# Moving part of the solo kernel's squares from ScalarE to GpSimd, dropping the input scale on x, and regrouping VectorE's sums and weighted updates

A Trainium2 kernel in raw Bass, reviewed for correctness before it was run.

## The reference

~~~python
import numpy as np
import jax
import jax.numpy as jnp
def _softmax(x, axis=-1):
    return jax.nn.softmax(x, axis=axis)
def _gelu(x):
    return jax.nn.gelu(x, approximate=True)
def _silu(x):
    return jax.nn.silu(x)
def _sigmoid(x):
    return jax.nn.sigmoid(x)
def _layernorm(x, axis=-1, eps=1e-05):
    m = jnp.mean(x, axis=axis, keepdims=True)
    v = jnp.var(x, axis=axis, keepdims=True)
    return (x - m) / jnp.sqrt(v + eps)
def _scatter_add(tgt, idx, src, axis=0):
    return tgt.at[idx].add(src)
def _segment_sum(src, seg, n):
    return jax.ops.segment_sum(src, seg, n)
kernel_name = 'mk_adj_resnorm_d2_adj_r2_0a8c50'
def setup_inputs(seed: int=0):
    np.random.seed(seed)
    _w = jnp.asarray
    def _rec_inputs():
        import jax
        import jax.numpy as jnp
        _gk = jax.random.key(seed)
        x = -0.0003482 + 1 * jax.random.normal(jax.random.fold_in(_gk, 1), (8, 1024, 512), jnp.float32)
        _a = jax.random.bernoulli(jax.random.fold_in(_gk, 2), 0.00390625, (8, 1024, 1024))
        _a = jnp.logical_or(_a, jnp.swapaxes(_a, -1, -2))
        _a = jnp.logical_or(_a, jnp.eye(1024, dtype=bool))
        _af = _a.astype(jnp.float32)
        _af = _af * jax.random.uniform(jax.random.fold_in(_gk, 3), (8, 1024, 1024), jnp.float32, 0.05, 0.999837)
        adj = _af
        return (x, adj)
    x, adj = _rec_inputs()
    def _L0_gnn_setup():
        import jax, jax.numpy as jnp
        import numpy as np
        B, K, D = (256, 36, 512)
        N_KERNELS = 4
        OUT_DIM = 512
        OUT_PER_KERNEL = OUT_DIM // N_KERNELS
        key = jax.random.key(seed)
        k1, k2, k3, k4, k5 = jax.random.split(key, 5)
        neighbourhood_features = jax.random.normal(k1, (B, K, D), dtype=jnp.float32)
        region_relation_weights = jax.random.uniform(k2, (B, K, K), dtype=jnp.float32)
        mean_relation = jax.random.uniform(k3, (N_KERNELS,), dtype=jnp.float32)
        precision_relation = jax.random.uniform(k4, (N_KERNELS,), dtype=jnp.float32)
        bound = 1.0 / np.sqrt(D)
        W = jax.random.uniform(k5, (N_KERNELS, OUT_PER_KERNEL, D), dtype=jnp.float32, minval=-bound, maxval=bound)
        return {'neighbourhood_features': neighbourhood_features, 'region_relation_weights': region_relation_weights, 'mean_relation': mean_relation, 'precision_relation': precision_relation, 'W': W}
    _L0_gnn_all = _L0_gnn_setup()
    _L0_gnn_in = {k: v for k, v in _L0_gnn_all.items() if k in ('mean_relation', 'precision_relation', 'W')}
    del _L0_gnn_all
    def _L1_gnn_setup():
        import jax, jax.numpy as jnp
        import numpy as np
        B, N, H, E = (64, 256, 512, 4)
        BN_EPS = 1e-05
        key = jax.random.key(seed)
        ks = jax.random.split(key, 6)
        x = jax.random.normal(ks[0], (B, N, H), dtype=jnp.float32)
        adj = jax.random.uniform(ks[1], (B, N, N), dtype=jnp.float32)
        stdv = 1.0 / np.sqrt(H)
        expert_w = jax.random.uniform(ks[2], (E, H, H), minval=-stdv, maxval=stdv, dtype=jnp.float32)
        r_std = 1.0 / np.sqrt(H)
        router_w = jax.random.uniform(ks[3], (H, E), minval=-r_std, maxval=r_std, dtype=jnp.float32)
        router_b = jax.random.uniform(ks[4], (E,), minval=-r_std, maxval=r_std, dtype=jnp.float32)
        bn_gamma = jnp.ones((E, H), dtype=jnp.float32)
        bn_beta = jnp.zeros((E, H), dtype=jnp.float32)
        return {'x': x, 'adj': adj, 'router_w': router_w, 'router_b': router_b, 'expert_w': expert_w, 'bn_gamma': bn_gamma, 'bn_beta': bn_beta}
    _L1_gnn_all = _L1_gnn_setup()
    _L1_gnn_in = {k: v for k, v in _L1_gnn_all.items() if k in ('router_w', 'router_b', 'expert_w', 'bn_gamma', 'bn_beta')}
    del _L1_gnn_all
    return {'x': x, 'adj': adj, 'L0_gnn_mean_relation': _L0_gnn_in['mean_relation'], 'L0_gnn_precision_relation': _L0_gnn_in['precision_relation'], 'L0_gnn_W': _L0_gnn_in['W'], 'L1_gnn_router_w': _L1_gnn_in['router_w'], 'L1_gnn_router_b': _L1_gnn_in['router_b'], 'L1_gnn_expert_w': _L1_gnn_in['expert_w'], 'L1_gnn_bn_gamma': _L1_gnn_in['bn_gamma'], 'L1_gnn_bn_beta': _L1_gnn_in['bn_beta']}
def reference(x, adj, L0_gnn_mean_relation, L0_gnn_precision_relation, L0_gnn_W, L1_gnn_router_w, L1_gnn_router_b, L1_gnn_expert_w, L1_gnn_bn_gamma, L1_gnn_bn_beta):
    import jax
    import jax.numpy as jnp
    def _L0_gnn_ref(neighbourhood_features, region_relation_weights, mean_relation, precision_relation, W):
        import jax, jax.numpy as jnp
        import numpy as np
        B, K, D = (256, 36, 512)
        N_KERNELS = 4
        OUT_DIM = 512
        OUT_PER_KERNEL = OUT_DIM // N_KERNELS
        b, k, d = neighbourhood_features.shape
        diff = (region_relation_weights[..., None] - mean_relation) ** 2
        w = jnp.exp(-0.5 * diff / (1e-14 + precision_relation ** 2))
        w = w / jnp.sum(w, axis=-1, keepdims=True)
        ws = jnp.sum(w, axis=2)
        weighted = ws[..., None] * neighbourhood_features[:, :, None, :]
        out = jnp.einsum('bknd,nod->bkno', weighted, W)
        return out.reshape(b, k, -1)
    def _L1_gnn_ref(x, adj, router_w, router_b, expert_w, bn_gamma, bn_beta):
        import jax, jax.numpy as jnp
        import numpy as np
        B, N, H, E = (64, 256, 512, 4)
        BN_EPS = 1e-05
        scores = x.mean(axis=1) @ router_w + router_b
        top1 = jnp.argmax(scores, axis=-1)
        n_exp = expert_w.shape[0]
        W = expert_w[top1]
        support = jnp.einsum('bnh,bhk->bnk', x, W)
        out = jnp.einsum('bnm,bmk->bnk', adj, support)
        s = jax.ops.segment_sum(out.sum(axis=1), top1, num_segments=n_exp)
        ss = jax.ops.segment_sum((out * out).sum(axis=1), top1, num_segments=n_exp)
        cnt = jax.ops.segment_sum(jnp.ones_like(top1, dtype=out.dtype), top1, num_segments=n_exp) * out.shape[1]
        cnt = jnp.maximum(cnt, 1.0)[:, None]
        mean = s / cnt
        var = ss / cnt - mean * mean
        m = mean[top1][:, None, :]
        inv = jax.lax.rsqrt(var[top1][:, None, :] + BN_EPS)
        y = (out - m) * inv * bn_gamma[top1][:, None, :] + bn_beta[top1][:, None, :]
        return jax.nn.relu(y)
    x = _layernorm(x + _L0_gnn_ref(x, adj, L0_gnn_mean_relation, L0_gnn_precision_relation, L0_gnn_W), axis=-1)
    x = _layernorm(x + _L1_gnn_ref(x, adj, L1_gnn_router_w, L1_gnn_router_b, L1_gnn_expert_w, L1_gnn_bn_gamma, L1_gnn_bn_beta), axis=-1)
    return x
_drawn_inputs = setup_inputs
def setup_inputs(seed=0):
    import zlib
    import numpy as np
    out = dict(_drawn_inputs(seed))
    spreads = {'L1_gnn_bn_gamma': (1.0, 0.2), 'L1_gnn_bn_beta': (0.0, 0.1)}
    factors = {}
    for name, (base, spread) in spreads.items():
        noise = np.random.default_rng([zlib.crc32(name.encode()), seed]).standard_normal(out[name].shape)
        drawn = base * np.exp(spread * noise) if base else spread * noise
        out[name] = jnp.asarray(drawn.astype(out[name].dtype))
    for name, factor in factors.items():
        out[name] = (out[name] * factor).astype(out[name].dtype)
    return out
~~~

## The kernel before

This version passed the check below.

Parts that the change does not touch are left out, as marked.

~~~python
from contextlib import ExitStack
import concourse.bass as bass
from concourse import mybir
ALU = mybir.AluOpType
ACT = mybir.ActivationFunctionType
F32 = mybir.dt.float32
F16 = mybir.dt.float16
I32 = mybir.dt.int32
AX_X = mybir.AxisListType.X
P = 128
LN_EPS = 1e-5
BN_EPS = 1e-5
SUM_SCALE = 2.0 ** 60
X_SCALE = 2.0 ** 4
W0_SCALE = 2.0 ** 8
ADJ_SCALE = 2.0 ** 10
X1_SCALE = 2.0 ** 8
OUT_EPS = LN_EPS * X1_SCALE ** 2
Z_SCALE = 2.0
W_SCALE = 2.0 ** 8
SOLO = 2
OTHERS = (0, 1, 3)
COLUMN = {0: 0, 1: 1, 3: 2, 2: 3}
ADJ_RING = 3
X_RING = 10
RING = 6
Z_LAG = 9
O_LAG = 13
def wait(eng, sem, value):
    if value > 0:
        eng.wait_ge(sem, value)
def gnn_program(nc, x, adj, mean_rel, prec_rel, w0, router_w, router_b, expert_w, gamma, beta, x1_spill,
                out_spill, w_planes, out):
    NB, NR, D = x.shape
    NK = mean_rel.shape[0]
    E = expert_w.shape[0]
    T = NR // P
    C = D // P
    G = 4
    HALF = NR // 2
    TILES = NB * T
    KW = D // NK
    LAST = TILES + O_LAG + 2
    KEPT = TILES - O_LAG - 1
    assert KEPT == TILES - 2 * T + 2
    assert T == 8 and C == 4 and NK == 4 and HALF == 512 and KW == P and E == 4
    with ExitStack() as ctx:
        def sb(name, shape, dt=F32):
            return ctx.enter_context(nc.sbuf_tensor(name, shape, dt))
        def sem(name):
            return ctx.enter_context(nc.semaphore(name))
        def sems(name, n):
            return [sem(f"{name}{i}") for i in range(n)]
        adj_in = sb("adj_in", [P, ADJ_RING, NR])
        x_in = sb("x_in", [P, X_RING, D])
        adjT = sb("adjT", [P, 2, 2, T, NR], F16)
        x1p = sb("x1p", [P, 2, 2, T, D], F16)
        w_sel = sb("w_sel", [P, 2, C, D], F16)
        w0T = sb("w0T", [P, 2, C, D], F16)
        x_turn = sb("x_turn", [P, 2, 2, 2, C, P], F16)
        adj_cut = sb("adj_cut", [P, 2, 2, NR], F16)
        wgt = sb("wgt", [P, 2, NK - 1, NR])
        zT = sb("zT", [P, 2, 2, C, HALF], F16)
# ... lines 64 to 103 left out
        ps_t = ctx.enter_context(nc.psum_tensor("ps_t", [P, 2, 512], F32))
        ps_z = ctx.enter_context(nc.psum_tensor("ps_z", [P, 2, 512], F32))
        ps_h = ctx.enter_context(nc.psum_tensor("ps_h", [P, 2, 512], F32))
        ps_o = ctx.enter_context(nc.psum_tensor("ps_o", [P, 512], F32))
        ps_s = ctx.enter_context(nc.psum_tensor("ps_s", [P, 512], F32))
        tot = ps_t[:].rearrange("p a n -> p (a n)")
        sc, sc_place = ps_s[0:1, 16:16 + E], ps_s[0:1, 24:24 + E]
        adj_landed, x_landed = sems("adj_landed", ADJ_RING), sems("x_landed", X_RING)
        adj_turned, x_turned = sems("adj_turned", 2), sems("x_turned", 2)
        x1_stored, o_stored = sems("x1_stored", X_RING // 2), sems("o_stored", 2)
        w_landed, w0_landed = sem("w_landed"), sem("w0_landed")
        experts_landed, planes_stored = sems("experts_landed", E), sem("planes_stored")
        gauss_landed, router_landed, bn_landed = sem("gauss_landed"), sem("router_landed"), sem("bn_landed")
        pe_h, pe_z, pe_o = (sem(f"pe_{k}") for k in ("h", "z", "o"))
        pe_mean, pe_score, pe_w0, pe_hot, pe_back = (sem(f"pe_{k}") for k in ("mean", "score", "w0", "hot", "back"))
        act_sq, act_w, act_solo = (sem(f"act_{k}") for k in ("sq", "w", "solo"))
        act_ln, act_rec, act_z, act_o = (sem(f"act_{k}") for k in ("ln", "rec", "z", "o"))
        act_w0 = sem("act_w0")
        act_bn, act_affine, act_ssq, act_out = (sem(f"act_{k}") for k in ("bn", "affine", "ssq", "out"))
        pool_small, pool_out, pool_affine = (sem(f"pool_{k}") for k in ("small", "out", "affine"))
        act_lnv, act_std = sem("act_lnv"), sem("act_std")
        dve_nmr, dve_out, dve_affine, dve_as = sem("dve_nmr"), sem("dve_out"), sem("dve_affine"), sem("dve_as")
        dve_tot, dve_ws, dve_rest, dve_y, dve_stat, dve_mv = (
            sem(f"dve_{k}") for k in ("tot", "ws", "rest", "y", "stat", "mv"))
        dve_z, dve_ostat, dve_omv, dve_sumT = (sem(f"dve_{k}") for k in ("z", "ostat", "omv", "sumT"))
        dve_routing, dve_route = sem("dve_routing"), sem("dve_route")
        pool_alpha, pool_gauss = sem("pool_alpha"), sem("pool_gauss")
        dve_w0, dve_wlo, dve_bn = sem("dve_w0"), sem("dve_wlo"), sem("dve_bn")
        dve_y2, dve_stat2, dve_mv2 = (sem(f"dve_{k}") for k in ("y2", "stat2", "mv2"))
        act_whi, pool_const, pool_nmr = sem("act_whi"), sem("pool_const"), sem("pool_nmr")
        pool_half, pool_var, pool_rstd = sem("pool_half"), sem("pool_var"), sem("pool_rstd")
        pool_as, pool_ah, pool_al = (sem(f"pool_{k}") for k in ("as", "ah", "al"))
        pool_xs, pool_xh, pool_xl = (sem(f"pool_{k}") for k in ("xs", "xh", "xl"))
        pool_neg, pool_x1, pool_1h, pool_1l = (sem(f"pool_{k}") for k in ("neg", "x1", "1h", "1l"))
        o_back, x1_back, y_stored = (sems(name, RING) for name in ("o_back", "x1_back", "y_stored"))
        xT, x_cut = x_turn[:, 0], x_turn[:, 1]
        def flat(tensor, names):
            return tensor.rearrange(f"p {names} -> p ({names})")
        PART = T * D // 2
        wgt_flat = flat(wgt[:], "a k n")
        adjT_flat = flat(adjT[:], "a h t n").bitcast(F32)
        x1p_flat = flat(x1p[:], "a h t n").bitcast(F32)
        zT_flat = flat(zT[:], "a h c n").bitcast(F32)
        def part(whole, i, at=0):
            return whole[:, at + i * PART:at + (i + 1) * PART]
        def parts(whole, i):
            return [part(whole, i), part(whole, i + 1)]
        r_mv = adj_in[:, 2, 0:8 * T].rearrange("p (i t s) -> p i t s", i=4, s=2)
        r_neg, r_std, r_nmr, r_lnv = (adj_in[:, 2, k * 4 * T:(k + 1) * 4 * T].rearrange("p (i t) -> p i t", i=4) for k in (2, 3, 4, 5))
        FIRST_KEPT = (TILES - T) % X_RING
        assert FIRST_KEPT + G == X_RING
# ... lines 155 to 160 left out
        y_areas = [None,
                   parts(adjT_flat, 0),
                   parts(x1p_flat, 0),
                   [part(flat(adj_in[:], "a n"), 0), part(x1p_flat, 2)],
                   parts(adjT_flat, 6),
                   parts(zT_flat, 0)]
# ... lines 167 to 191 left out
        END_ROWS = NB * T - G
# ... lines 193 to 196 left out
        BY_POOL = (2, 5)
        DVE_COLS, ACT_COLS, POOL_COLS = slice(0, 2 * P), slice(2 * P, HALF), slice(HALF, NR)
# ... lines 199 to 208 left out
        FLUSH = TILES - T + Z_LAG
# ... lines 210 to 233 left out
        BN_VAR, BN_DONE, BN_ALL = 16, 21, 23
        block = ctx.enter_context(nc.Block())
        @block.sync
        def _(sp):
# ... lines 238 to 240 left out
            def load_adj(m):
                wait(sp, act_solo, m - ADJ_RING + 1)
                sp.dma_start(adj_in[:, m % ADJ_RING, :], adj_tiles[m]).then_inc(adj_landed[m % ADJ_RING], 16)
            def load_x(m):
                if m >= X_RING:
# ... lines 246 to 249 left out
            def turn_adj(m):
# ... lines 251 to 253 left out
                if t == 0:
                    wait(sp, pe_z, (b - 2) * T + G)
                if t == G:
                    wait(sp, pe_z, (b - 2) * T + T)
                sp.wait_ge(pool_al, m + 1)
                sp.dma_start_transpose(adjT[:, b % 2, :, :, t * P:(t + 1) * P].rearrange("p h t n -> p (h t) n"),
                                       flat(adj_cut[:, m % 2], "h n")).then_inc(adj_turned[m % 2], 16)
            def turn_x(m):
                wait(sp, pe_h, m - 1)
                sp.wait_ge(pool_xl, m + 1)
                sp.dma_start_transpose(xT[:, m % 2].rearrange("p h c n -> p (h c) n"),
                                       flat(x_cut[:, m % 2], "h c n")).then_inc(x_turned[m % 2], 16)
# ... lines 266 to 268 left out
            def fetch_o(n):
                i, b = n % RING, batch_of(n)
                if n == 1:
                    sp.wait_ge(dve_ws, NK * (TILES - 1))
                    for k in range(2):
                        sp.wait_ge(o_stored[k], KEPT // 2 * 16)
# ... lines 275 to 295 left out
            def store_y(n):
                for g in range(2):
# ... lines 298 to 306 left out
                    else:
                        sp.wait_ge(pool_out, n * T + (g + 1) * G - (G if n == NB - 1 else 0))
                    sp.dma_start(dst, y_buf[n][g]).then_inc(y_stored[n % RING], 16)
            def fetch_x1(n):
# ... lines 311 to 321 left out
                for g in range(2):
# ... lines 323 to 325 left out
                    sp.dma_start(y_buf[n][g], src).then_inc(x1_back[i], 16)
            sp.dma_start(two_var[:], prec_rel.rearrange("(o k) -> o k", o=1).broadcast_to([P, NK])).then_inc(gauss_landed, 16)
            load_adj(0)
            load_x(0)
# ... lines 330 to 339 left out
            for n in range(LAST):
# ... lines 341 to 350 left out
                if (u + 1) % T == 0 and 0 <= u + 1 < TILES:
# ... lines 352 to 357 left out
                    sp.wait_ge(dve_route, m + 1)
                    wait(sp, pe_o, u + 1)
                    if m == 0:
                        sp.wait_ge(planes_stored, 16 * E)
# ... lines 362 to 396 left out
            for i in range(RING):
                sp.wait_ge(y_stored[i], len(range(i, NB, RING)) * 32 + (16 if i == (NB - 1) % RING else 0))
        @block.gpsimd
        def _(pool):
            g = nc.gpsimd
            def cut_adj(m):
                tile, cut = adj_in[:, m % ADJ_RING, :], adj_cut[:, m % 2]
                pool.wait_ge(adj_landed[m % ADJ_RING], 16 * (m // ADJ_RING + 1))
                if m == 0:
                    pool.wait_ge(dve_as, 1)
                else:
                    g.tensor_scalar(tile, tile, ADJ_SCALE, 1.0, ALU.mult, ALU.mult).then_inc(pool_as, 1)
                    pool.wait_ge(pool_as, m)
                wait(pool, adj_turned[m % 2], 16 * (m // 2))
                g.tensor_scalar(cut[:, 0, :], tile, 1.0, 1.0, ALU.mult, ALU.mult).then_inc(pool_ah, 1)
                pool.wait_ge(pool_ah, m + 1)
                g.tensor_tensor(cut[:, 1, :], tile, cut[:, 0, :], ALU.subtract).then_inc(pool_al, 1)
            def cut_x(m):
                tile, cut = x_in[:, m % X_RING, :], x_cut[:, m % 2].rearrange("p h c n -> p h (c n)")
                pool.wait_ge(x_landed[m % X_RING], 16 * (m // X_RING + 1))
                g.tensor_scalar(tile, tile, X_SCALE, 1.0, ALU.mult, ALU.mult).then_inc(pool_xs, 1)
                pool.wait_ge(pool_xs, m + 1)
                wait(pool, x_turned[m % 2], 16 * (m // 2))
                g.tensor_scalar(cut[:, 0, :], tile, 1.0, 1.0, ALU.mult, ALU.mult).then_inc(pool_xh, 1)
                pool.wait_ge(pool_xh, m + 1)
                g.tensor_tensor(cut[:, 1, :], tile, cut[:, 0, :], ALU.subtract).then_inc(pool_xl, 1)
            def norm_pair(p):
                pool.wait_ge(pool_half, 1)
                pool.wait_ge(dve_mv, 2 * p + 2)
                g.tensor_scalar(rstd[:, p % 2, :], y_mv[:, p % 2, :, 1], X1_SCALE ** -2, LN_EPS * (X_SCALE / X1_SCALE) ** 2,
                                ALU.mult, ALU.add).then_inc(pool_var, 1)
                pool.wait_ge(pool_var, p + 1)
                g.tensor_tensor(rstd[:, p % 2, :], rstd[:, p % 2, :], minus_half[:, 0:2], ALU.pow).then_inc(pool_rstd, 1)
                g.tensor_scalar(neg_mean[:, p % 2, :], y_mv[:, p % 2, :, 0], -1.0, 1.0, ALU.mult, ALU.mult).then_inc(pool_neg, 1)
                pool.wait_ge(pool_neg, p + 1)
                pool.wait_ge(pool_rstd, p + 1)
                for m in (2 * p, 2 * p + 1):
                    b, t = m // T, m % T
                    row = x_in[:, m % X_RING, :]
                    g.tensor_scalar(row, row, neg_mean[:, p % 2, m % 2:m % 2 + 1], rstd[:, p % 2, m % 2:m % 2 + 1],
                                    ALU.add, ALU.mult).then_inc(pool_x1, 1)
                    pool.wait_ge(pool_x1, m + 1)
                    if t == 0:
                        wait(pool, pe_z, (b - 1) * T)
                        if b == 1:
                            pool.wait_ge(planes_stored, 16 * E)
                    g.tensor_scalar(x1p[:, b % 2, 0, t, :], row, 1.0, 1.0, ALU.mult, ALU.mult).then_inc(pool_1h, 1)
                    pool.wait_ge(pool_1h, m + 1)
# ... lines 445 to 452 left out
            pool.wait_ge(pool_half, 1)
            g.tensor_tensor(two_var[:], two_var[:], two_var[:], ALU.mult).then_inc(pool_alpha, 1)
            pool.wait_ge(pool_alpha, 1)
            g.tensor_scalar(two_var[:], two_var[:], 1e-14, 2.0, ALU.add, ALU.mult).then_inc(pool_alpha, 1)
            pool.wait_ge(pool_alpha, 2)
            g.tensor_tensor(root[:], two_var[:], minus_half[:, 0:NK], ALU.pow).then_inc(pool_alpha, 1)
            g.tensor_scalar(neg_mu[:], neg_mu[:], -1.0, 1.0, ALU.mult, ALU.mult).then_inc(pool_alpha, 1)
            pool.wait_ge(pool_alpha, 4)
            g.tensor_scalar(spread_of[:], root[:], 1.0 / ADJ_SCALE, 1.0, ALU.mult, ALU.mult).then_inc(pool_gauss, 1)
            g.tensor_tensor(neg_mu[:], neg_mu[:], root[:], ALU.mult).then_inc(pool_gauss, 1)
            cut_adj(0)
            cut_x(0)
            cut_x(1)
            for n in range(TILES + 4):
                if n + 1 < TILES:
                    cut_adj(n + 1)
                if n + 2 < TILES:
                    cut_x(n + 2)
                if n % 2 == 1 and 0 <= n - 3 < TILES:
                    norm_pair((n - 3) // 2)
            smalls = [0]
            def minus_mean(n, first, last):
                at, even, odd = n % 4, slice(first, last, 2), slice(first + 1, last, 2)
                pool.wait_ge(dve_mv2, even_rows(n * T + last))
                g.tensor_scalar(r_neg[:, at, even], r_mv[:, at, even, 0], -1.0, 1.0, ALU.mult, ALU.mult).then_inc(pool_small, 1)
                pool.wait_ge(dve_y2, n * T + last)
                g.tensor_scalar(r_neg[:, at, odd], r_mv[:, at, odd, 0], -1.0 / D, 1.0, ALU.mult, ALU.mult).then_inc(pool_small, 1)
                smalls[0] += 2
                pool.wait_ge(pool_small, smalls[0])
            def minus_mean_over_std(n, first, last):
                at, rows = n % 4, slice(first, last)
                g.tensor_tensor(r_nmr[:, at, rows], r_neg[:, at, rows], r_std[:, at, rows], ALU.mult).then_inc(pool_nmr, 1)
            def norm_rows(n, rows):
                for t in rows:
                    row = y_row(n, t)
                    g.tensor_scalar(row, row, r_neg[:, n % 4, t:t + 1], r_std[:, n % 4, t:t + 1],
                                    ALU.add, ALU.mult).then_inc(pool_out, 1)
            def affine(n, columns):
                i, b = n % RING, batch_of(n)
                for k in range(C):
                    g.tensor_scalar(o_chunk(i, k)[:, columns], o_chunk(i, k)[:, columns], b_sb[:, b, k:k + 1],
                                    b_sb[:, b, C + k:C + k + 1], ALU.mult, ALU.add).then_inc(pool_affine, 1)
            pool.wait_ge(act_o, TILES)
            pool.wait_ge(dve_affine, C)
            affine(0, POOL_COLS)
            pool.wait_ge(dve_bn, BN_ALL)
            pool.wait_ge(*landed_o(BY_POOL[0]))
            affine(BY_POOL[0], slice(0, NR))
            for n in range(NB):
                if n == 2:
                    pool.wait_ge(*landed_o(BY_POOL[1]))
                    affine(BY_POOL[1], slice(0, NR))
                if n in (0, NB - 1):
                    minus_mean(n, 0, G)
                    pool.wait_ge(act_std, std_group(n, 0))
                    norm_rows(n, range(0, G))
                if n == 0:
                    minus_mean(n, G, T)
                    pool.wait_ge(act_std, std_group(n, 1))
                    norm_rows(n, range(G, T))
                if 0 < n < NB - 1:
                    minus_mean(n, 0, T)
                    pool.wait_ge(act_std, std_group(n, 1))
                    if n == NB - 2:
                        minus_mean_over_std(n, G, T)
                    norm_rows(n, range(0, G if n == NB - 2 else T))
        @block.scalar
        def _(act):
            s = nc.scalar
            act.dma_start(neg_mu[:], mean_rel.rearrange("(o k) -> o k", o=1).broadcast_to([P, NK])).then_inc(gauss_landed, 16)
            s.preload_act_table_set("natural_log_exp_and_others")
            spread = [act.alloc_register(f"spread{k}") for k in range(NK)]
            def load_spread(k):
                act.reg_load(spread[k], spread_of[0:1, k:k + 1].bitcast(I32))
            def square(n, k, to):
                s.activation(to, adj_in[:, n % ADJ_RING, :], ACT.Square, bias=neg_mu[:, k:k + 1],
                             scale=spread[k]).then_inc(act_sq, 1)
            def weigh_others(n):
                act.wait_ge(act_sq, NK * n + NK - 1)
                w = flat(wgt[:, n % 2], "k n")
                s.activation(w, w, ACT.Exp, scale=-1.0).then_inc(act_w, 1)
            def weigh_solo(n):
                act.wait_ge(act_sq, NK * n + NK)
                wait(act, dve_ws, NK * n - 1)
                s.activation(tot, adj_in[:, n % ADJ_RING, :], ACT.Exp, scale=-1.0).then_inc(act_solo, 1)
            def sum_reciprocal(m):
                act.wait_ge(dve_tot, 3 * m + 3)
                s.activation(tot, tot, ACT.Ln, scale=SUM_SCALE).then_inc(act_ln, 1)
                act.wait_ge(act_ln, m + 1)
                s.activation(tot, tot, ACT.Exp, scale=-1.0).then_inc(act_rec, 1)
            def take_z(units):
                for u in units:
                    half, k = u % T // G, u % G
                    act.wait_ge(pe_z, u + 1)
                    if k == 0:
                        wait(act, pe_o, u - G)
                    if u == 0:
                        act.wait_ge(planes_stored, 16 * E)
                    s.activation(zT[:, 0, half, k, :], ps_z[:, u % 2, :], ACT.Copy,
                                 scale=Z_SCALE / (ADJ_SCALE * X1_SCALE)).then_inc(act_z, 1)
            def take_o(n):
                for u in o_units(n):
                    k = u % G
                    act.wait_ge(pe_o, u + 1)
                    if u >= KEPT:
                        act.wait_ge(dve_ws, NK * (TILES if u // T == NB - 1 else TILES - 1))
                        for j in range(2):
                            act.wait_ge(adj_turned[j], 16 * TILES // 2)
                    else:
                        wait(act, o_stored[k % 2], u // 2 * 16)
                        wait(act, dve_ostat, u - 1)
                    if u == TILES - 1:
                        act.wait_ge(dve_ostat, TILES)
                    s.activation(out_unit(u), ps_out(u), ACT.Copy).then_inc(act_o, 1)
            for n in range(LAST):
                if n < TILES:
                    wait(act, pool_as, n)
                    wait(act, dve_ws, NK * (n - 1))
                    if n == 1:
                        act.wait_ge(pe_w0, C)
                    if n == 0:
                        act.wait_ge(dve_as, 1)
                        act.wait_ge(pool_gauss, 2)
                    for j, k in enumerate(OTHERS):
                        if n == 0:
                            load_spread(k)
                        square(n, k, wgt[:, n % 2, j, :])
                if 1 <= n <= 2 * E:
                    e, part_ = expert_half(n - 1)
                    act.wait_ge(experts_landed[e], 16)
                    s.activation(planes(e)[:, 0, part_], expert_in(e)[:, part_], ACT.Copy, scale=W_SCALE).then_inc(act_whi, 1)
                if z_taken_first(n - 1):
                    take_z(z_halves(n - 1)[0])
                take_o(n - 1)
                if not z_taken_first(n - 1):
                    take_z(z_halves(n - 1)[0])
                if n < TILES:
                    act.wait_ge(pool_al, n + 1)
                    if n == 0:
                        load_spread(SOLO)
                    square(n, SOLO, adj_in[:, n % ADJ_RING, :])
                if 0 <= n - 1 < TILES:
                    sum_reciprocal(n - 1)
                if n < TILES:
                    weigh_others(n)
                    take_z(z_halves(n - 1)[1])
                    weigh_solo(n)
                if n == 0:
                    for c in range(C):
                        act.wait_ge(pe_w0, c + 1)
                        s.activation(w0T[:, 0, c, :], w0_banks[c], ACT.Copy, scale=W0_SCALE).then_inc(act_w0, 1)
            act.wait_ge(dve_bn, BN_VAR)
            s.activation(e_lnv[:], e_sq[:], ACT.Ln, bias=eps_bn).then_inc(act_bn, 1)
            act.wait_ge(act_bn, 1)
            s.activation(e_sb[:, :, 0:C], e_lnv[:], ACT.Exp, scale=-0.5).then_inc(act_bn, 1)
            act.wait_ge(dve_bn, BN_DONE)
            def affine(n, chunks):
                i, b = n % RING, batch_of(n)
                if n == 1:
# ... lines 612 to 614 left out
                if n > 0:
                    act.wait_ge(*landed_o(n))
                columns = ACT_COLS if n == 0 else slice(0, NR)
                for k in chunks:
                    s.activation(o_chunk(i, k)[:, columns], o_chunk(i, k)[:, columns], ACT.Identity,
                                 bias=b_sb[:, b, C + k:C + k + 1], scale=b_sb[:, b, k:k + 1]).then_inc(act_affine, 1)
            def odd_squares(n, h):
                for t in (h * G + 1, h * G + 3):
                    k = n * G + t // 2
                    act.wait_ge(dve_y2, n * T + t + 1)
                    wait(act, act_ssq, k - 1)
                    s.activation(ps_z[:, k % 2, :], y_row(n, t), ACT.Square, bias=r_mv[:, n % 4, t, 0:1],
                                 scale=-float(D), accum_out=r_mv[:, n % 4, t, 1:2]).then_inc(act_ssq, 1)
            def norm(n, rows):
                for t in rows:
                    row = y_row(n, t)
                    s.activation(row, row, ACT.Identity, bias=r_nmr[:, n % 4, t:t + 1],
                                 scale=r_std[:, n % 4, t:t + 1]).then_inc(act_out, 1)
            lns = [0]
            def inverse_std(n, first, last):
                at = n % 4
                groups = [(slice(first, last), 1.0)]
# ... lines 637 to 640 left out
                for rows, scale in groups:
                    s.activation(r_lnv[:, at, rows], r_mv[:, at, rows, 1], ACT.Ln, bias=eps_out, scale=scale).then_inc(act_lnv, 1)
                lns[0] += len(groups)
                act.wait_ge(act_lnv, lns[0])
                s.activation(r_std[:, at, first:last], r_lnv[:, at, first:last], ACT.Exp, scale=-0.5).then_inc(act_std, 1)
            affine(0, range(C))
            affine(1, range(C))
# ... lines 648 to 666 left out
        def _(dve):
# ... lines 668 to 672 left out
            dve.wait_ge(adj_landed[0], 16)
            v.tensor_scalar(adj_in[:, 0, :], adj_in[:, 0, :], ADJ_SCALE, None, ALU.mult).then_inc(dve_as, 1)
            def split_w0():
                for c in range(C):
# ... lines 677 to 748 left out
            def y_mean_var(m):
                dve.wait_ge(dve_stat, m + 1)
                wait(dve, pool_x1, m // 2 * 2 - 2)
                v.memset(pad, 0.0)
                v.bn_aggr(y_mv[:, m // 2 % 2, m % 2, :], y_stat[:, m % 2, :]).then_inc(dve_mv, 1)
            def o_stats(u):
                b, half, k = u // T, u % T // G, u % G
                if u == TILES - 1:
                    dve.wait_ge(pe_o, u + 1)
                else:
                    dve.wait_ge(act_o, u + 1)
                v.bn_stats(o_stat[:, b % 2, k, half, :], ps_out(u) if u == TILES - 1 else out_unit(u)).then_inc(dve_ostat, 1)
                chunks = range(C) if k == 3 else ()
                if b == NB - 1:
# ... lines 763 to 770 left out
            def row_sums(m):
                dve.wait_ge(act_rec, m + 1)
                for j in range(NK - 1):
# ... lines 774 to 776 left out
                    route(m + 1, j)
                dve.wait_ge(dve_ws, NK * m + NK - 1)
                v.tensor_reduce(rest[:], wsum[:, m % 2, 0:NK - 1], AX_X, ALU.add).then_inc(dve_rest, 1)
                dve.wait_ge(dve_rest, m + 1)
                v.tensor_scalar(wsum[:, m % 2, NK - 1:NK], rest[:], -1.0, NR / W0_SCALE,
                                ALU.mult, ALU.add).then_inc(dve_ws, 1)
                route(m + 1, 3)
            def weighted(m, kernels):
                if m not in range(TILES):
                    return
                if kernels[0] == 0:
                    dve.wait_ge(pe_h, m + 1)
                    dve.wait_ge(pool_xl, m + 1)
                    dve.wait_ge(dve_ws, NK * m + NK)
                row = x_in[:, m % X_RING, :]
                for k in kernels:
# ... lines 793 to 798 left out
                if kernels[-1] == NK - 1:
                    last.then_inc(dve_y, 1)
            def sum_of_two(n, j):
                if n not in range(TILES):
                    return
                if j == 0:
                    dve.wait_ge(act_w, n + 1)
                    dve.wait_ge(act_solo, n + 1)
                wait(dve, dve_tot, 3 * n + j if j else 0)
                v.tensor_tensor(tot, tot, wgt[:, n % 2, j, :], ALU.add).then_inc(dve_tot, 1)
            for n in range(LAST):
                if 0 <= n - 2 < TILES:
# ... lines 811 to 820 left out
                    dve.wait_ge(act_whi, n)
                    v.scalar_tensor_tensor(out=planes(e)[:, 1, part_], in0=expert_in(e)[:, part_], scalar=W_SCALE,
                                           in1=planes(e)[:, 0, part_], op0=ALU.mult, op1=ALU.subtract).then_inc(dve_wlo, 1)
                if n % T == 3 and 0 < n // T <= NB:
                    b = n // T - 1
                    dve.wait_ge(pe_mean, b + 1)
                    v.tensor_copy(sumT[:], ps_s[:, 0:C]).then_inc(dve_sumT, 1)
                    dve.wait_ge(dve_sumT, 2 * b + 1)
                    v.tensor_tensor(sumT[:], sumT[:], ps_s[:, C:2 * C], ALU.add).then_inc(dve_sumT, 1)
                if 0 <= n - 1 < TILES:
                    row_sums(n - 1)
                    if n == FLUSH - 1:
                        for u in z_unit(n):
                            low_z(u)
                else:
                    for k in range(5):
                        route(n, k)
                weighted(n - 1, (0, 1))
                sum_of_two(n, 0)
                weighted(n - 1, (2,))
                sum_of_two(n, 1)
                weighted(n - 1, (3,))
                sum_of_two(n, 2)
                if n == 0:
                    split_w0()
                if n == TILES + 6:
                    expert_shares()
                if n == TILES + 7:
                    expert_partial()
            dve.wait_ge(dve_omv, NB)
            newest = o_mv[:, NB - 1]
            then(v.tensor_tensor(bn_a[:, 0:C], newest[:, :, 0], newest[:, :, 0], ALU.mult))
            then(v.tensor_tensor(newest[:, :, 1], newest[:, :, 1], bn_a[:, 0:C], ALU.add))
            then(v.tensor_tensor(e_sum[:], flat(newest, "c s").rearrange("p (o k) -> p o k", o=1).broadcast_to([P, E, 2 * C]),
                                 hot_part[:, NB - 1, :].rearrange("p (e o) -> p e o", o=1).broadcast_to([P, E, 2 * C]),
                                 ALU.mult))
            then(v.tensor_tensor(e_sum[:], e_sum[:], e_part[:], ALU.add))
            e_mean = e_sum[:].rearrange("p e (c s) -> p e c s", s=2)[:, :, :, 0]
            e_msq = e_sum[:].rearrange("p e (c s) -> p e c s", s=2)[:, :, :, 1]
            e_scale, e_bias = e_sb[:, :, 0:C], e_sb[:, :, C:2 * C]
            then(v.tensor_tensor(e_bias, e_mean, e_mean, ALU.mult))
# ... lines 862 to 866 left out
            then(v.tensor_tensor(e_bias, betT[:], e_bias, ALU.subtract))
            def batch_shares(first, last):
                count = last - first
                prod = bn_a[:, 0:count * 2 * C * E].rearrange("p (b k e) -> p b k e", k=2 * C, e=E)
                of_expert = e_sb[:].rearrange("p e k -> p k e").rearrange("p (o k) e -> p o k e", o=1)
                of_batch = hot[:, first:last, :].rearrange("p b (o e) -> p b o e", o=1)
                then(v.tensor_tensor(prod, of_expert.broadcast_to([P, count, 2 * C, E]),
                                     of_batch.broadcast_to([P, count, 2 * C, E]), ALU.mult))
                then(v.tensor_reduce(b_sb[:, first:last, :], prod, AX_X, ALU.add))
            batch_shares(NB - 1, NB)
            assert done[0] == BN_DONE
            dve.wait_ge(act_o, TILES - G)
            for k in range(C):
                v.tensor_scalar(o_chunk(0, k)[:, DVE_COLS], o_chunk(0, k)[:, DVE_COLS], b_sb[:, NB - 1, k:k + 1],
                                b_sb[:, NB - 1, C + k:C + k + 1], ALU.mult, ALU.add).then_inc(dve_affine, 1)
            batch_shares(0, NB - 1)
            assert done[0] == BN_ALL
            def tail_stats(j):
                d = even_rows(j)
                dve.wait_ge(dve_y2, j + 1)
                wait(dve, dve_mv2, d - 1)
                v.bn_stats(y_stat[:, d % 2, :], y_row(j // T, j % T)).then_inc(dve_stat2, 1)
            def tail_mean_var(j):
# ... lines 890 to 897 left out
            for j in range(NB * T + 2):
                if j < NB * T:
                    n, t = j // T, j % T
                    if t == 0:
                        wait(dve, *landed(x1_back, n))
                    row = y_row(n, t)
                    if t == 0:
                        wait(dve, pool_out, (n - 3) * T)
                    dve.wait_ge(pe_back, j + 1)
                    if is_even(j):
                        v.scalar_tensor_tensor(out=row, in0=ps_y[t % 4], scalar=0.0, in1=row, op0=ALU.max,
                                               op1=ALU.add).then_inc(dve_y2, 1)
                    else:
                        v.scalar_tensor_tensor(out=row, in0=ps_y[t % 4], scalar=0.0, in1=row, op0=ALU.max, op1=ALU.add,
# ... lines 912 to 924 left out
        def _(pe):
            te = nc.tensor
            PRODUCTS = ((0, 0), (0, 1), (1, 0))
# ... lines 928 to 942 left out
            def h_product(n):
                pe.wait_ge(x_turned[n % 2], 16 * (n // 2 + 1))
                wait(pe, dve_y, n - 1)
                for c in range(C):
                    for i, (left, right) in enumerate(PRODUCTS):
# ... lines 948 to 950 left out
            def z_product(u):
                b, half, k = u // T, u % T // G, u % G
                if k == 0:
                    for j in range(2):
                        pe.wait_ge(adj_turned[j], 16 * (u + G) // 2)
                wait(pe, dve_z, u - 1)
                for t in range(T):
                    if u % T == 0:
# ... lines 959 to 966 left out
            def o_product(u):
# ... lines 968 to 972 left out
                if second_bank(u):
                    pe.wait_ge(dve_ws, NK * TILES)
                wait(pe, act_o, u - 1 if u > KEPT + 2 else u)
                for c in range(C):
                    for i, (left, right) in enumerate(PRODUCTS):
# ... lines 978 to 980 left out
            for n in range(LAST):
# ... lines 982 to 1002 left out
                if n % T == 6 and 0 <= n - 6 < TILES:
                    b = n // T
                    pe.wait_ge(pool_1l, b * T + G)
                    wait(pe, dve_route, b)
                    mean(b, 0)
            for n in range(NB):
                for t in range(T):
# ... lines 1010 to 1015 left out
                    if n > 0 and t == 0:
                        pe.wait_ge(*affine_done(n))
                    wait(pe, dve_y2, n * T + t - 3)
                    for c in range(C):
                        last = te.transpose(ps_y[t % 4][:, c * P:(c + 1) * P], o_chunk(n % RING, c)[:, t * P:(t + 1) * P],
                                            ident[:])
                    last.then_inc(pe_back, 1)
_INS = ['x', 'adj', 'L0_gnn_mean_relation', 'L0_gnn_precision_relation', 'L0_gnn_W', 'L1_gnn_router_w',
        'L1_gnn_router_b', 'L1_gnn_expert_w', 'L1_gnn_bn_gamma', 'L1_gnn_bn_beta']
def kernel(**inputs):
# ... lines 1026 to 1031 left out
    for name in _INS:
        a = _np.ascontiguousarray(inputs[name])
        arrays[f"in_{name}_dram"] = a
        args.append(nc.dram_tensor(f"in_{name}_dram", a.shape, _mybir.dt.from_np(a.dtype), kind="ExternalInput").ap())
    nb, rows, width = inputs['x'].shape
    x1_spill = nc.dram_tensor("x1_spill", (nb, rows, width), F32, kind="Internal").ap()
    out_spill = nc.dram_tensor("out_spill", (nb, width, rows), F32, kind="Internal").ap()
    out = nc.dram_tensor("out_0_dram", (nb, rows, width), F32, kind="ExternalOutput").ap()
    experts, _, wide = inputs['L1_gnn_expert_w'].shape
    w_planes = nc.dram_tensor("w_planes", (experts, 128, 2, width // 128, wide), _mybir.dt.float16, kind="Internal").ap()
# ... lines 1042 to 1045 left out
~~~

## The change

The change takes work off ScalarE, the busiest engine in the tile loop. From tile `SQ_FROM` on, GpSimd computes the first `POOL_SQ` columns of the SOLO kernel's squared distance in place, and ScalarE squares only the remaining columns. GpSimd gets time for this because x is no longer multiplied by `X_SCALE` before it is cut into fp16 planes, and the layer-norm epsilon is adjusted to match. VectorE finishes all three `sum_of_two` steps before the last weighted updates, so the reciprocal of the sum can start earlier.

~~~diff
--- before.py
+++ after.py
@@ -10,15 +10,16 @@
 P = 128
 LN_EPS = 1e-5
 BN_EPS = 1e-5
 SUM_SCALE = 2.0 ** 60
-X_SCALE = 2.0 ** 4
 W0_SCALE = 2.0 ** 8
 ADJ_SCALE = 2.0 ** 10
 X1_SCALE = 2.0 ** 8
 OUT_EPS = LN_EPS * X1_SCALE ** 2
 Z_SCALE = 2.0
 W_SCALE = 2.0 ** 8
+POOL_SQ = 256
+SQ_FROM = 9
 SOLO = 2
 OTHERS = (0, 1, 3)
 COLUMN = {0: 0, 1: 1, 3: 2, 2: 3}
 ADJ_RING = 3
@@ -132,9 +133,10 @@
         dve_y2, dve_stat2, dve_mv2 = (sem(f"dve_{k}") for k in ("y2", "stat2", "mv2"))
         act_whi, pool_const, pool_nmr = sem("act_whi"), sem("pool_const"), sem("pool_nmr")
         pool_half, pool_var, pool_rstd = sem("pool_half"), sem("pool_var"), sem("pool_rstd")
         pool_as, pool_ah, pool_al = (sem(f"pool_{k}") for k in ("as", "ah", "al"))
-        pool_xs, pool_xh, pool_xl = (sem(f"pool_{k}") for k in ("xs", "xh", "xl"))
+        pool_xh, pool_xl = (sem(f"pool_{k}") for k in ("xh", "xl"))
+        pool_line, pool_sq = sem("pool_line"), sem("pool_sq")
         pool_neg, pool_x1, pool_1h, pool_1l = (sem(f"pool_{k}") for k in ("neg", "x1", "1h", "1l"))
         o_back, x1_back, y_stored = (sems(name, RING) for name in ("o_back", "x1_back", "y_stored"))
         xT, x_cut = x_turn[:, 0], x_turn[:, 1]
         def flat(tensor, names):
@@ -413,18 +415,23 @@
                 g.tensor_tensor(cut[:, 1, :], tile, cut[:, 0, :], ALU.subtract).then_inc(pool_al, 1)
             def cut_x(m):
                 tile, cut = x_in[:, m % X_RING, :], x_cut[:, m % 2].rearrange("p h c n -> p h (c n)")
                 pool.wait_ge(x_landed[m % X_RING], 16 * (m // X_RING + 1))
-                g.tensor_scalar(tile, tile, X_SCALE, 1.0, ALU.mult, ALU.mult).then_inc(pool_xs, 1)
-                pool.wait_ge(pool_xs, m + 1)
                 wait(pool, x_turned[m % 2], 16 * (m // 2))
                 g.tensor_scalar(cut[:, 0, :], tile, 1.0, 1.0, ALU.mult, ALU.mult).then_inc(pool_xh, 1)
                 pool.wait_ge(pool_xh, m + 1)
                 g.tensor_tensor(cut[:, 1, :], tile, cut[:, 0, :], ALU.subtract).then_inc(pool_xl, 1)
+            def square(m):
+                cols = adj_in[:, m % ADJ_RING, 0:POOL_SQ]
+                pool.wait_ge(act_sq, NK * m + NK - 1)
+                g.tensor_scalar(cols, cols, spread_of[:, SOLO:SOLO + 1], neg_mu[:, SOLO:SOLO + 1],
+                                ALU.mult, ALU.add).then_inc(pool_line, 1)
+                pool.wait_ge(pool_line, m - SQ_FROM + 1)
+                g.tensor_tensor(cols, cols, cols, ALU.mult).then_inc(pool_sq, 1)
             def norm_pair(p):
                 pool.wait_ge(pool_half, 1)
                 pool.wait_ge(dve_mv, 2 * p + 2)
-                g.tensor_scalar(rstd[:, p % 2, :], y_mv[:, p % 2, :, 1], X1_SCALE ** -2, LN_EPS * (X_SCALE / X1_SCALE) ** 2,
+                g.tensor_scalar(rstd[:, p % 2, :], y_mv[:, p % 2, :, 1], X1_SCALE ** -2, LN_EPS / X1_SCALE ** 2,
                                 ALU.mult, ALU.add).then_inc(pool_var, 1)
                 pool.wait_ge(pool_var, p + 1)
                 g.tensor_tensor(rstd[:, p % 2, :], rstd[:, p % 2, :], minus_half[:, 0:2], ALU.pow).then_inc(pool_rstd, 1)
                 g.tensor_scalar(neg_mean[:, p % 2, :], y_mv[:, p % 2, :, 0], -1.0, 1.0, ALU.mult, ALU.mult).then_inc(pool_neg, 1)
@@ -467,8 +474,10 @@
                 if n + 1 < TILES:
                     cut_adj(n + 1)
                 if n + 2 < TILES:
                     cut_x(n + 2)
+                if SQ_FROM <= n < TILES:
+                    square(n)
                 if n % 2 == 1 and 0 <= n - 3 < TILES:
                     norm_pair((n - 3) // 2)
             smalls = [0]
             def minus_mean(n, first, last):
@@ -523,17 +532,18 @@
             s.preload_act_table_set("natural_log_exp_and_others")
             spread = [act.alloc_register(f"spread{k}") for k in range(NK)]
             def load_spread(k):
                 act.reg_load(spread[k], spread_of[0:1, k:k + 1].bitcast(I32))
-            def square(n, k, to):
-                s.activation(to, adj_in[:, n % ADJ_RING, :], ACT.Square, bias=neg_mu[:, k:k + 1],
+            def square(n, k, to, first=0):
+                s.activation(to, adj_in[:, n % ADJ_RING, first:NR], ACT.Square, bias=neg_mu[:, k:k + 1],
                              scale=spread[k]).then_inc(act_sq, 1)
             def weigh_others(n):
                 act.wait_ge(act_sq, NK * n + NK - 1)
                 w = flat(wgt[:, n % 2], "k n")
                 s.activation(w, w, ACT.Exp, scale=-1.0).then_inc(act_w, 1)
             def weigh_solo(n):
                 act.wait_ge(act_sq, NK * n + NK)
+                wait(act, pool_sq, n - SQ_FROM + 1)
                 wait(act, dve_ws, NK * n - 1)
                 s.activation(tot, adj_in[:, n % ADJ_RING, :], ACT.Exp, scale=-1.0).then_inc(act_solo, 1)
             def sum_reciprocal(m):
                 act.wait_ge(dve_tot, 3 * m + 3)
@@ -589,9 +599,12 @@
                 if n < TILES:
                     act.wait_ge(pool_al, n + 1)
                     if n == 0:
                         load_spread(SOLO)
-                    square(n, SOLO, adj_in[:, n % ADJ_RING, :])
+                    first = POOL_SQ if n >= SQ_FROM else 0
+                    if first:
+                        act.wait_ge(act_sq, NK * n + NK - 1)
+                    square(n, SOLO, adj_in[:, n % ADJ_RING, first:NR], first)
                 if 0 <= n - 1 < TILES:
                     sum_reciprocal(n - 1)
                 if n < TILES:
                     weigh_others(n)
@@ -835,13 +848,11 @@
                 else:
                     for k in range(5):
                         route(n, k)
                 weighted(n - 1, (0, 1))
-                sum_of_two(n, 0)
-                weighted(n - 1, (2,))
-                sum_of_two(n, 1)
-                weighted(n - 1, (3,))
-                sum_of_two(n, 2)
+                for j in range(NK - 1):
+                    sum_of_two(n, j)
+                weighted(n - 1, (2, 3))
                 if n == 0:
                     split_w0()
                 if n == TILES + 6:
                     expert_shares()
~~~

## The check

The check is the build for the chip, then a run in the instruction-level simulator with its race detector on. The run must end, and the outputs must be finite and agree with the reference within bounds. The ways it can end:

A. it passes
B. a data race: two accesses to the same memory (SBUF, PSUM or DRAM) that nothing orders, a PSUM bank conflict among them
C. a semaphore race: a wait that different increments can meet, or an increment or clear that is not ordered with a wait and can change what the wait sees
D. deadlock or hang: instructions wait on each other for ever, whether the build finds the cycle, the simulator stops, or the run times out
E. NaN or inf turns up in an output or on the way
F. wrong values: finite, but they differ from the reference by more than the check allows
G. a read of memory that was never written or still holds another tile's data, or an access out of bounds
H. the build refuses the kernel: no space, an operand or instruction that the hardware rules do not allow, or a check of the builder such as low-precision accumulation
I. the chip stops the program with an error

## The review, before the run

**Shared tile `adj_in[:, m % 3]`, the riskiest part.** GpSimd now overwrites columns 0:256 in place.
- ScalarE's three OTHERS squares read the whole tile. GpSimd waits for `act_sq >= NK * m + NK - 1`. With four increments per tile, 4m+3 means exactly those three are done.
- The solo square cannot supply that count. ScalarE waits for the same value before issuing it (`if first: act.wait_ge(act_sq, NK * n + NK - 1)`).
- The solo square writes columns 256:1024 only, so the two writers are disjoint.
- `weigh_solo` reads the whole tile after `act_sq >= 4n+4` and `wait(act, pool_sq, n - SQ_FROM + 1)`.
- The next load into the slot waits on `act_solo`, so it follows GpSimd's writes through ScalarE. The tail's reuse of `adj_in` comes after the same chain.
- GpSimd's own `cut_adj(m)` reads precede its write in program order on the same partitions. The old ScalarE code had the same kind of write-after-read with no wait.

**Counts.** At m=9, `pool_line` and `pool_sq` reach 1 and both waits ask for 1. At m=63 both are 55. For n<9, `wait` gets a value of 0 or less and emits nothing. The read after write between the line and its square is covered by the `pool_line` wait.

**Scalars.** `spread_of` and `neg_mu` are written by GpSimd, which never waits on `pool_gauss` itself. ScalarE waits `pool_gauss >= 2` before its first square, and GpSimd waits on `act_sq`, so the chain closes. The formula `(tile * spread_of + neg_mu)^2` equals ScalarE's Square with that scale and bias.

**Deadlock, the place that deserves least trust.** `weigh_solo(n)` now needs GpSimd's iteration n through `square(n)`. That includes `cut_adj(n+1)` and `cut_x(n+2)`, and hence `load_adj(n+1)`, `turn_adj(n-1)`, `load_x(n+2)` and `turn_x(n)` on SP.
- `load_adj(n+1)` needs `act_solo >= n-1`, which is `weigh_solo(n-2)`.
- `turn_x(n)` needs `pe_h >= n-1`. VectorE's iteration n-1 already used that, and `sum_reciprocal(n-1)` waits for that iteration's sums.
- `norm_pair` at GpSimd iteration n-1 needs `dve_mv >= n-2`, from the start of VectorE iteration n-1.
- Its `pe_z` wait for tile 8b asks for units up to 8b-9, an earlier PE iteration.
- `z_product(8b)` needs the `norm_pair` of GpSimd iteration 8b+9. That now follows `square(8b+9)`, which needs only ScalarE's OTHERS squares of that tile.

No cycle appears. The residual risk is SP's loop order, which is not shown. A `load_adj(n+3)` placed before `turn_x(n)` would close a cycle; an order that turns first is far more natural.

**x path.** `cut_x` no longer writes the tile. Its hi cut waits on `x_landed` and `x_turned`, and its lo cut on `pool_xh`. VectorE updates the row only after `pool_xl >= m+1`, which carries the DMA's completion with it.

**Scaling.** Before, y was 16 times too large and epsilon was multiplied by 16². Now y is unscaled and epsilon is `LN_EPS / X1_SCALE ** 2`, so rstd is still `X1_SCALE / sqrt(var + eps)`. `wsum` carries only `1 / W0_SCALE`, so the residual sum keeps matching scales.

**fp16 planes.** For x near 1 the lo plane is at most about 2^-11, with subnormal spacing 2^-24. The two planes keep an absolute error near 3e-8. Even flushed subnormals would cost at most 6e-5 per element.

**VectorE regrouping.** `weighted(n - 1, (2, 3))` starts at 2, so the waits stay with `(0, 1)`. It ends at 3, so `dve_y` still rises once per tile. The second and third `sum_of_two` of a tile wait for the previous `dve_tot`. `tot` and `ps_h` are in different banks, so ScalarE's Ln beside the last updates does not collide.

**Build.** No visible line still names `X_SCALE` or `pool_xs`. The semaphore count rises by one, to about 118. The GpSimd operands are all SBUF, and `[P, 1]` scalars are already used in `norm_pair`.

Chances: A 82%, B 4%, C 2%, D 6%, E 1%, F 3%, G 0.5%, H 1%, I 0.5%.
Forecast: A

## The result

The version passed the check. It also gave the right result on a Trainium2 chip.

## An earlier try

An earlier version of this change failed with a data race:

~~~text
RaceCondition: Single-core race (core 0)
WRITE(adj_in) without proper synchronization with prior op READ(adj_in) which is Activation instruction #86, but this WRITE is only synchronized with Activation instructions through #81.
Prior Instruction I-3007 : ACT Activation out=[dt.float32@wgt_set+5120:[[6144, 128], [1, 1024]]] in=[dt.float32@adj_in_set:[[3072, 128], [1, 1024]], dt.float32@neg_mu_set+3:[[4, 128], [1, 1]], R[Activation_spread3], 0] func=ActivationFunctionType.Square  update:S[act_sq]++1
Current Instruction I-3009 : ACT Activation wait:S[pool_al]>=10 out=[dt.float32@adj_in_set+256:[[3072, 128], [1, 768]]] in=[dt.float32@adj_in_set+256:[[3072, 128], [1, 768]], dt.float32@neg_mu_set+2:[[4, 128], [1, 1]], R[Activation_spread2], 0] func=ActivationFunctionType.Square  update:S[act_sq]++1
~~~

From that version to this one:

~~~diff
--- before.py
+++ after.py
@@ -595,18 +595,20 @@
                     take_z(z_halves(n - 1)[0])
                 take_o(n - 1)
                 if not z_taken_first(n - 1):
                     take_z(z_halves(n - 1)[0])
                 if n < TILES:
                     act.wait_ge(pool_al, n + 1)
                     if n == 0:
                         load_spread(SOLO)
                     first = POOL_SQ if n >= SQ_FROM else 0
+                    if first:
+                        act.wait_ge(act_sq, NK * n + NK - 1)
                     square(n, SOLO, adj_in[:, n % ADJ_RING, first:NR], first)
                 if 0 <= n - 1 < TILES:
                     sum_reciprocal(n - 1)
                 if n < TILES:
                     weigh_others(n)
                     take_z(z_halves(n - 1)[1])
                     weigh_solo(n)
                 if n == 0:
                     for c in range(C):
~~~

## Why

**ScalarE's own write after read.** The earlier try decides this place. The three OTHERS squares read all 1024 columns of `adj_in[:, n % 3]`, and the solo square then writes columns 256:1024 of the same tile from the same engine. The refused write carried `wait:S[pool_al]>=10`. That wait asks for n + 1, so n = 9, the first trip on which `first` is 256. The prior read wrote `wgt_set+5120`, which is 1 × 3072 + 2 × 1024, so j = 2 and kernel 3, the last of the OTHERS.

`pool_al` is raised by GpSimd's cuts, and the detector found the write ordered with ScalarE's own instructions only through #81, while the read is #86. The added `act.wait_ge(act_sq, NK * n + NK - 1)` waits for that read. At n = 9 it asks for 39, which is 36 from nine tiles plus three OTHERS squares. Only these lines differ between the refused and the passing version.

For n < 9 the solo square overwrites the whole tile in place after the same reads, with no `act_sq` wait, and passes. The visible difference is that the written window has the same start and length as the read one. No run isolates that rule, so it remains a reading of the evidence.

**GpSimd's write after ScalarE's reads.** `pool.wait_ge(act_sq, NK * m + NK - 1)` asks for the same count. The solo square cannot supply it early, since it waits for that value itself. A wait one lower would leave the last OTHERS read unordered with the write (not run).

**GpSimd's write after its own reads.** `cut_adj(m)` reads the whole tile and `square(m)` later writes columns 0:256. Waits on later GpSimd instructions lie between. In trip m, `cut_adj(m + 1)` runs first and waits `pool_ah` at m + 2, which an instruction behind tile m's subtract raises. The last tile has no `cut_adj(64)`. There `square(62)`, which follows `cut_adj(63)` in code, waits `pool_line` at 62 − 9 + 1 = 54.

**Joining the halves.** `weigh_solo` reads all 1024 columns after `act_sq` ≥ 4n + 4 and `wait(act, pool_sq, n - SQ_FROM + 1)`. `pool_sq` is 1 after tile 9 and 55 after tile 63, matching the waits. Without this line the Exp would read columns that GpSimd may still be writing (not run).

**No cycle.** VectorE's `weighted(n - 1, (2, 3))` comes after `sum_of_two(n, 0)`, as kernels 2 and 3 did before the change, and that step waits `act_solo` ≥ n + 1. From n = 9 that needs `square(n)`, which stands behind `cut_x(n + 2)`. This needs `turn_x(n)`, then `pe_h` ≥ n − 1, then `h_product(n - 2)`, which asks for `dve_y` ≥ n − 3. That value comes from trips before n. The passing run closes the parts of SP's loop that are not printed.

**Numbers.** Before, y was 16 times larger, epsilon carried `X_SCALE` squared, and the row and its reciprocal deviation cancelled to `X1_SCALE`. Now y is unscaled and epsilon is `LN_EPS / X1_SCALE ** 2`, so the product is unchanged. The old epsilon would be 256 times too large for the new rows (not run).

**Not settled.** No run leaves out the GpSimd waits or the `pool_sq` wait, and no speed is shown.

## On a chip

The version gave the right result on a Trainium2 chip, so nothing is left open about that run's values. Whether the move saves time, and how often the chip run was repeated, is not shown. The Trainium skill's page "SBUF — State Buffer" says GpSimd and VectorE share a port pair, so the new GpSimd work may block VectorE at times; no timing shown settles it.

## The review in hindsight

The forecast was right. The deciding step was the count on the shared tile: "With four increments per tile, 4m+3 means exactly those three are done", with the solo square held to the same value, disjoint columns, and `pool_sq` joining the halves.

There is one real flaw. Of GpSimd overwriting what `cut_adj(m)` read, the review said these reads "precede its write in program order on the same partitions. The old ScalarE code had the same kind of write-after-read with no wait." The old ScalarE write covered exactly the window that had been read; the new one covers part of it. The earlier try shows a partial window refused on ScalarE although program order held. Waits that close the GpSimd case are the `pool_ah` wait in `cut_adj(m + 1)` and, for the last tile, the `pool_line` wait in `square(62)`; no run shows whether GpSimd needs them. Both lines are printed.

For the same reason the review saw the ScalarE wait under `if first:` only as a guard on the count. It did not name the hazard within ScalarE that the wait removes.

The deadlock trace was sound and said openly that it depended on SP's unseen order.

## What to carry to other kernels

When an in-place step is narrowed to part of a tile, check again every earlier read of that tile on the same engine. Here a full-window overwrite passed with no wait, and the same step narrowed to start at column 256 was reported as a race. Give it a wait on the count that the last such read raises. When a tile is split between two engines, check that its next reader is ordered after both engines' writes, by waits on both counters or through a chain of waits.
